# A change to a kernel

A Trainium2 kernel in raw Bass. Each change is traced through the code before it is run; then its result is given, and at the end why.

## The inputs

From the reference program:

~~~python
kernel_name = 'mk_gps_d1_gnn_r8_9fde68'
~~~

The reference program's inputs, by name, type and shape:

~~~text
x: float32 [6250, 256]
src: int32 [200000]
dst: int32 [200000]
edge_weight: float32 [200000]
L0_mix_W_qk: float32 [2, 256, 256]
L0_mix_b_qk: float32 [2, 256]
L0_mix_W_v: float32 [256, 256]
L0_mix_b_v: float32 [256]
L0_mix_gamma: float32 [256]
L0_mix_beta: float32 [256]
L0_ffn_router_w: float32 [8, 256]
L0_ffn_w1: float32 [8, 256, 256]
L0_ffn_b1: float32 [8, 256]
L0_ffn_w2: float32 [8, 256, 256]
L0_ffn_b2: float32 [8, 256]
~~~

## The kernel

This version passes the check below. Parts that the changes do not touch are left out, as marked.

~~~python
from contextlib import ExitStack
import concourse.bass as bass
from concourse import mybir
import numpy as np
F32 = mybir.dt.float32
BF16 = mybir.dt.bfloat16
I32 = mybir.dt.int32
U16 = mybir.dt.uint16
U32 = mybir.dt.uint32
ALU = mybir.AluOpType
ACT = mybir.ActivationFunctionType
AX = mybir.AxisListType
P = 128
N = 6250
D = 256
KC = D // P
E = 200000
NEXP = 8
NXT = (2 * N + NEXP * (P - 1)) // P
EPS = 1e-5
GT = 4
GROUP = GT * P
NG = N // GROUP
TAIL = N - NG * GROUP
NT = NG * GT + 1
NB = NT
NQ = 7
KG, GN, DN = 4, 3, 3
CB = KG + DN
SC = GN + DN
NCH = NQ * CB
LP, SP2 = 17, 15
REAL = (2 * LP,) * KG + (2 * SP2,) * DN
LAST_REAL = (30, 29, 29, 29) + (2 * SP2,) * DN
FULL = GN * P
HP = LP - LP // 2
COLS = KG * 2 * LP + DN * 2 * SP2
ET = NQ * COLS
TILES = (NQ - 1) * sum(REAL) + sum(LAST_REAL)
assert len(REAL) == len(LAST_REAL) == CB and TILES * P >= E and NCH <= P
assert NXT % 2 == 1 and NXT <= P
assert 0 < TAIL <= P and NG % 2 == 0 and NQ % 2 == 1
def groups(eng, step):
    for j in range(2):
        step(j, 0, j, [P] * GT)
    with eng.Fori(1, NG // 2) as pair:
        for j in range(2):
            step(pair * 2 + j, pair, j, [P] * GT)
    step(NG, NG // 2, 0, [TAIL])
class Stage:
    def __init__(self, nc, name):
        self.nc, self.name, self.ctx = nc, name, ExitStack()
    def __enter__(self):
        self.ctx.__enter__()
        return self
    def __exit__(self, *a):
        return self.ctx.__exit__(*a)
    def sb(self, name, shape, dt=F32):
        return self.ctx.enter_context(self.nc.sbuf_tensor(f"{self.name}_{name}", shape, dt))
    def ps(self, name, shape, dt=F32):
        return self.ctx.enter_context(self.nc.psum_tensor(f"{self.name}_{name}", shape, dt))
    def sem(self, name):
        return self.ctx.enter_context(self.nc.semaphore(f"{self.name}_{name}"))
def wait_then_pass(eng, sem, value, passed):
    if isinstance(value, int):
        if value > 0:
            eng.wait_ge(sem, value)
        return
    eng.wait_ge(sem, value)
    eng.sem_inc(passed, 1)
def node_view(dram, g, rows):
    if len(rows) == GT:
        return dram[bass.ds(g * GROUP, GROUP), :].rearrange("(s p) d -> p s d", p=P)
    return dram[g * GROUP:g * GROUP + rows[0], :]
def node_tiles(sb, g, rows):
    if len(rows) == GT:
        return sb[:, bass.ds(g * GT, GT), :]
    return sb[0:rows[0], g * GT, :]
# ... lines 79 to 85 stand in the diff
    assert NE % 2 == 0
    HALVES = 2 * CB
    HOTS = CB
    HOT_AT = 0
    HOT_STEPS = 4
    CHAIN_AT = HOT_AT + HOT_STEPS
    LINKS_A_STEP = 5
    CHAIN_STEPS = -(-LP // LINKS_A_STEP)
    BASE_AT = CHAIN_AT + CHAIN_STEPS
    OFF_AT = BASE_AT + 1
    SLOT_AT = OFF_AT + 1
    SLOT_STEPS = 4
    HALF_AT = SLOT_AT + SLOT_STEPS
    BIN_AT = HALF_AT + 2
    KEEP_AT = BIN_AT + 4
    MERGE_AT = KEEP_AT + 4 * (KG - 1) + 1
    LAST_AT = KEEP_AT + 4 * (CB - 1)
    assert LAST_AT < NB
    UNPACK_AT = LAST_AT + 3
    assert UNPACK_AT < NB
    LINKS = 1 + LP + KG + 5 + 3 + 2 + CB + 2 * KG + 6 + 4 * (GN + 1) + 1 + 4
    def __init__(self, nc, st, above, iota49, iota128, part, ident, low_i):
        self.nc, self.above, self.iota49, self.iota128, self.ident, self.low_i = nc, above, iota49, iota128, ident, low_i
        self.part = part
        NV, NE = self.NV, self.NE
        self.blk = st.sb("blk", [P, ET], BF16)
        self.idb = st.sb("idb", [P, ET], BF16)
        self.w1b = st.sb("w1b", [P, ET], BF16)
        self.w2b = st.sb("w2b", [P, ET], BF16)
        self.values = (self.idb, self.w1b, self.w2b)
        self.cmin = st.sb("cmin", [P, NCH])
        self.cmax = st.sb("cmax", [P, NCH])
        self.low = st.sb("low", [NCH, 1])
        self.high = st.sb("high", [NCH, 1])
        self.span = st.sb("span", [NCH, 1])
        self.ones = st.sb("ones", [P, P], BF16)
        self.lowb = st.sb("lowb", [P, NCH])
        self.onehot = st.sb("onehot", [P, LP, CB, NB, 2], BF16)
        RH = st.sb("RH", [P, 2 * HP * NV * NB * 2], BF16)
        self.R = RH[:, :].rearrange("p (j t v b h) -> p j t v b h", j=2, t=HP, v=NV, b=NB)
        BH = st.sb("BH", [P, (LP + 1) * CB * NB * 2], BF16)
        self.before = BH[:, :].rearrange("p (t c b h) -> p t c b h", t=LP + 1, c=CB, b=NB)
        self.start = st.sb("start", [P, CB, NB, 2], BF16)
        self.total = st.sb("total", [P, CB, NB], BF16)
        self.slot = st.sb("slot", [P, LP, CB, 2], BF16)
        self.wrap = st.sb("wrap", [P, LP, 2], BF16)
        self.offset = st.sb("offset", [P, KG + 1, NB])
        self.over = st.sb("over", [P, NB])
        self.offset_i = st.sb("offset_i", [P, KG, NB], I32)
        self.first_i = st.sb("first_i", [P, KG, NB], I32)
        self.tile_i = st.sb("tile_i", [P, KG, NB], I32)
        self.tile_of = st.sb("tile_of", [P, KG, NB], I32)
        self.mask = st.sb("mask", [P, KG, NB], I32)
        self.found = st.sb("found", [P, 3, KG, NB], I32)
        self.picked = st.sb("picked", [P, 3, KG, NB], I32)
        self.paired = st.sb("paired", [P, 3, 2, NB], I32)
        self.merged = st.sb("merged", [P, 3, GN + 1, NB], I32)
        self.most = st.sb("most", [P, 3 * NQ])
        SL = st.sb("SL", [P, 2 * HP * P * 2], BF16)
        self.SL = SL[:, :].rearrange("p (j t s h) -> p j t s h", j=2, t=HP, s=P)
        self.spare = SL[:, :].bitcast(F32)
        self.raw = st.sb("raw", [P, CB, NV, NB])
        self.ones_f = self.raw[0:NCH, 0:2, :, :].rearrange("p k v b -> p (k v b)")[:, 0:P]
        self.diag = self.raw[0:NCH, 0:2, :, :].rearrange("p k v b -> p (k v b)")[:, P:P + NCH]
        self.bits = [self.raw[:, :, v, :].bitcast(I32) for v in range(NV)]
        self.recb = st.sb("recb", [P, NB, NE], BF16)
        self.recd = st.sb("recd", [P, NB, DN])
        self.scale = st.sb("scale", [P, NB, SC])
        self.src_of = st.sb("src_of", [P, DN, NB], I32)
        self.dst_of = st.sb("dst_of", [P, DN, NB], I32)
        self.sign_of = st.sb("sign_of", [P, DN, NB], I32)
        self.weight_of = st.sb("weight_of", [P, DN, NB], I32)
        self.next_rows = st.sb("next_rows", [P, NB, GN], I32)
        self.iota128b = st.sb("iota128b", [P, P, 2], BF16)
        self.iota49b = st.sb("iota49b", [P, NB, 2], BF16)
        self.slots_of = self.iota128b
        self.blocks_of = self.iota49b
        self.held = self.values
        self.src_i = BH[:, 0:2 * ET].bitcast(I32)
        self.dst_i = BH[:, 2 * ET:4 * ET].bitcast(I32)
# ... lines 166 to 239 left out
    def all_gather(a):
        return a.rearrange("p (q c) -> p q c", q=NQ)[:, :, 0:KG * 2 * LP].rearrange("p q (k j) -> p q k j", k=KG)
    @staticmethod
    def all_dense(a):
        return a.rearrange("p (q c) -> p q c", q=NQ)[:, :, KG * 2 * LP:COLS].rearrange("p q (k j) -> p q k j", k=DN)
# ... lines 245 to 278 left out
    def dve_lists(self, dve, n):
# ... lines 280 to 284 left out
        if n < 3:
            of, a, b = ((self.all_gather, 0, KG), (self.all_dense, KG, CB))[n - 1]
            for to, what in ((self.cmin, ALU.min), (self.cmax, ALU.max)):
                self.link(dve, nc.vector.tensor_reduce(to[:, :].rearrange("p (q k) -> p q k", q=NQ)[:, :, a:b],
# ... lines 289 to 321 left out
    def dve_relate(self, dve):
# ... lines 323 to 327 left out
        lows = self.lowb[:, :].rearrange("p (q k) -> p q k", q=NQ)
        for of, a, b, width in ((self.all_gather, 0, KG, 2 * LP), (self.all_dense, KG, CB, 2 * SP2)):
            last = nc.vector.tensor_tensor(
                of(self.dst_f), of(self.dst_f),
                lows[:, :, a:b].rearrange("p q (k a) -> p q k a", a=1).to_broadcast([P, NQ, b - a, width]),
# ... lines 333 to 390 left out
    def dve_share(self, dve, q, n):
        nc, onehot, before = self.nc, self.onehot, self.before
# ... lines 393 to 425 left out
        if n == self.OFF_AT:
# ... lines 427 to 437 left out
            left = FULL if q + 1 < NQ else FULL - P
# ... lines 439 to 558 left out
def norm_stage(nc, x, W_k, b_k, src_t, dst_t, ew_t, xn_dram, xnT_dram, keyT, gmax, ident, bins):
# ... lines 560 to 562 left out
    with Stage(nc, "ln") as st:
# ... lines 564 to 593 left out
        PIECES = {3: [("list", 0), ("list", 1)], 4: [("list", 2), ("list", 3)], 5: [("list", 4)], 6: [("bin", 0)],
                  7: [("bin", 1)], 8: [("bin", 2)], 9: [("bin", 3)], 10: [("bin", 4)], 11: [("bin", 5)],
                  12: [("bin", 6), ("bin", 7)]}
        with nc.Block() as block:
# ... lines 598 to 629 left out
            def _(dve):
# ... lines 631 to 651 left out
                for g in range(NG + 1):
# ... lines 653 to 672 left out
                    for what, k in PIECES.get(g, []):
                        if what == "list":
# ... lines 675 to 768 left out
def mix_stage(nc, x, W_q, b_q, W_v, b_v, gamma, beta, xn_dram, h, h_in, keyT, gmax, ident, bins, wqbn):
    PB = 3
    U = 2 * NG + 1
    with Stage(nc, "mix") as st:
# ... lines 773 to 818 left out
        order = list(range(FIRST, NB))
        IN_SUMS = {u: [order.pop(0) for _ in range(2 if u % 2 and u > 1 else 1)] for u in range(U)}
        IN_CHAIN = [[order.pop(0) for _ in range(k)] for k in (0, 0, 3, 2)]
        assert sorted(sum(IN_SUMS.values(), []) + sum(IN_CHAIN, [])) == list(range(FIRST, NB))
# ... lines 823 to 1027 left out
def edge_stage(nc, xn_dram, xnT_dram, low_i, flag, h, h_in, ident, iota128, bins, wqbn, bias_parts, router_w, rwT, logits, hn_dram):
    with Stage(nc, "edge") as st:
# ... lines 1030 to 1033 left out
        bad = st.sb("bad", [1, 3])
        bad1 = st.sb("bad1", [1, 1])
        win = [bins.win0, st.sb("win1", [P, DN, D])]
        hots = st.sb("hots", [P, 2, NE // 2, P, 2], BF16)
        row_hots = st.sb("row_hots", [P, 2, DN, P])
        weighted = st.sb("weighted", [P, 2, SC, P])
        A = st.sb("A", [P, 2, DN, P])
        G = bins.G
        ap = [st.ps(f"ap{j}", [P, DN * P]) for j in range(2)]
        op = [st.ps(f"op{j}", [P, D]) for j in range(2)]
        mm = bins.mm
        LASTQ = NQ - 1
        HB = 4
        hnb = bins.spare[:, 0:HB * D].rearrange("p (j d) -> p j d", j=HB)
        at = HB * D
        hnT = bins.spare[:, at:at + 2 * D].rearrange("p (j k r) -> p j k r", j=2, k=KC)
        at += 2 * D
        rws = bins.spare[0:NEXP, at:at + D]
        at += D
        stats = bins.spare[:, at:at + 12].rearrange("p (j s) -> p j s", j=2)
        at += 12
        mv = bins.spare[:, at:at + 2 * HB].rearrange("p (j s) -> p j s", j=HB)
        at += 2 * HB
        std, rstd = (bins.spare[:, at + i * HB:at + (i + 1) * HB] for i in range(2))
        at += 2 * HB
        eps = bins.spare[:, at:at + 1]
        tp = (bins.bp[:, 0:D], bins.base[0][:, 0:D])
        scores = bins.base[1][:, 0:NT * NEXP].rearrange("p (t e) -> p t e", e=NEXP)
        win_in = bins.win_in
        xs, xs_in = bins.xs, [st.sem(f"xs_in{j}") for j in range(2)]
        split, bias_ready = st.sem("split"), st.sem("bias_ready")
        xnT_view = xnT_dram.rearrange("(c p) n -> p c n", p=P)
        mixes = [(q, b) for q in range(NQ) for b in bins.MIXES[q]]
        mix_number = {qb: i for i, qb in enumerate(mixes)}
        assert len(mixes) == NB
        flag_in = st.sem("flag_in")
        bounds = st.sem("bounds")
        c = st.sem("c")
        hot_done = st.sem("hot_done")
        weighted_done = bins.weighted_done
        gathered = bins.gathered
        a_done = st.sem("a_done")
        a_kept = st.sem("a_kept")
        stepped = st.sem("stepped")
        summed = st.sem("summed")
        rw_in = st.sem("rw_in")
        rw_turned = st.sem("rw_turned")
        rw_out = st.sem("rw_out")
        var_done = st.sem("var_done")
        std_done = st.sem("std_done")
        rstd_done = st.sem("rstd_done")
        hn_done = st.sem("hn_done")
        h_done = st.sem("h_done")
        turned = st.sem("turned")
        evacuated = st.sem("evacuated")
        scored = st.sem("scored")
        hn_out = [st.sem(f"hn_out{j}") for j in range(HB)]
        def rows_of(t):
            return TAIL if t == NT - 1 else P
        STEPS = NQ * NB
        with nc.Block() as block:
            @block.sync
            def _(sp):
                def load_windows(q):
                    for i in range(DN):
                        first = sp.value_load(low_i[0:1, q * CB + KG + i:q * CB + KG + i + 1], min_val=0, max_val=N - P)
                        sp.dma_start(win[q % 2][:, i, :], xn_dram[bass.ds(first, P), :]).then_inc(win_in[q % 2], 16)
                def load_xs(i):
                    if i >= len(mixes):
                        return
                    if i >= 2:
                        q, b = mixes[i - 2]
                        sp.wait_ge(stepped, q * NB + b + 1)
                    b = mixes[i][1]
                    r = rows_of(b)
                    sp.dma_start(xs[i % 2][:, :, 0:r], xnT_view[:, :, b * P:b * P + r]).then_inc(xs_in[i % 2], 16)
                load_windows(1)
                sp.wait_ge(bias_ready, 1)
                load_xs(0)
                load_xs(1)
# ... lines 1114 to 1129 stand in the diff
            def _(pool):
                for q in range(NQ):
                    if q > 0:
                        bins.pool_rows(pool, q)
                    for t in range(max(q * NB, AHEAD), (q + 1) * NB):
                        pool.wait_ge(stepped, t - AHEAD + 1)
                        bins.pool_gather(pool, xn_dram, t)
            @block.tensor
            def _(pe):
                def turn(t):
                    r = rows_of(t)
                    pe.wait_ge(hn_done, t + 1)
                    if t >= 2:
                        pe.wait_ge(evacuated, t - 1)
                    for k in range(KC):
                        last = transpose(nc, tp[t % 2][:, k * P:k * P + r], hnb[0:r, t % HB, k * P:(k + 1) * P], ident, r)
                    last.then_inc(turned, 1)
                def score(t):
                    r = rows_of(t)
                    pe.wait_ge(evacuated, t + 1)
                    for k in range(KC):
                        last = nc.tensor.matmul(scores[0:r, t, :], hnT[:, t % 2, k, 0:r], rwT[:, k, :],
                                                start=k == 0, stop=k == KC - 1)
                    last.then_inc(scored, 1)
                def route(b):
                    if b == 2:
                        pe.wait_ge(bins.decoded, NQ)
                        pe.wait_ge(rw_in, 16)
                        for k in range(KC):
                            last = nc.tensor.transpose(tp[0][:, k * NEXP:(k + 1) * NEXP], rws[:, k * P:(k + 1) * P],
                                                       ident[0:NEXP, 0:NEXP])
                        last.then_inc(rw_turned, 1)
                    if b == 5:
                        pe.wait_ge(rw_out, 1)
                    if b == 6:
                        pe.wait_ge(c, 4)
                    if 0 <= b - 5 < NT:
                        turn(b - 5)
                    if 0 <= b - 7 < NT:
                        score(b - 7)
                def products(q, b):
                    t = q * NB + b
                    j = t % 2
                    rb = t % AHEAD
                    pe.wait_ge(weighted_done, t + 1)
                    if t >= 2:
                        pe.wait_ge(a_kept, t - 1)
                    for i in range(DN):
                        last = nc.tensor.matmul(ap[j][:, i * P:(i + 1) * P], row_hots[:, j, i, :],
                                                weighted[:, j, GN + i, :], start=True, stop=True)
                    last.then_inc(a_done, 1)
                    if q + 1 < NQ:
                        bins.pe_share(pe, q + 1, b)
                    else:
                        route(b)
                    if t >= 2:
                        pe.wait_ge(summed, t - 1)
                    mixed = (q, b) in mix_number
                    if mixed:
                        i = mix_number[q, b]
                        if i == 0:
                            pe.wait_ge(bias_ready, 1)
                        pe.wait_ge(xs_in[i % 2], (i // 2 + 1) * 16)
                        for k in range(KC):
                            nc.tensor.matmul(op[j][:, :], xs[i % 2][:, k, :], wqbn[:, k, :], start=k == 0, stop=False)
                        nc.tensor.matmul(op[j][:, :], bins.ones[0:3, :], bias_parts[:, :], start=False, stop=False)
                    pe.wait_ge(gathered[rb], (t // AHEAD + 1) * 16 * GN)
                    for i in range(GN):
                        nc.tensor.matmul(op[j][:, :], weighted[:, j, i, :], G[rb][:, i, :], start=i == 0 and not mixed,
                                         stop=False)
                    pe.wait_ge(a_kept, t + 1)
                    for i in range(DN):
                        last = nc.tensor.matmul(op[j][:, :], A[:, j, i, :], win[q % 2][:, i, :], start=False,
                                                stop=i == DN - 1)
                    last.then_inc(stepped, 1)
                for q in range(NQ):
                    pe.wait_ge(win_in[q % 2], (q // 2 + 1) * 16 * DN)
                    for b in range(NB):
                        products(q, b)
                        if q + 1 == NQ and b == 0:
# ... lines 1210 to 1215 left out
            def _(act):
# ... lines 1217 to 1255 left out
                for q in range(NQ):
                    for b in range(NB):
                        if q + 1 < NQ:
# ... lines 1259 to 1262 left out
                        elif q + 1 < NQ:
                            weigh(q + 1, 0)
                        if q + 1 == NQ:
# ... lines 1266 to 1269 left out
            def _(dve):
# ... lines 1271 to 1307 left out
                def flag_chain():
# ... lines 1309 to 1314 left out
                    spans = mm[0:1, P:P + NCH].rearrange("p (q k) -> p q k", q=NQ)
# ... lines 1316 to 1323 left out
                def measure(t):
                    r = rows_of(t)
                    dve.wait_ge(summed, LASTQ * NB + t + 1)
# ... lines 1327 to 1341 left out
                def route(b):
                    if b == 0:
                        dve.wait_ge(bins.half_binned, NQ * bins.HALVES)
# ... lines 1345 to 1353 left out
                for q in range(NQ):
                    for b in range(NB):
# ... lines 1356 to 1359 left out
                        if q + 1 < NQ:
# ... lines 1361 to 1365 left out
                    if q + 1 < NQ:
                        bins.dve_decode(dve, q + 1)
                        one_hots(q + 1, 0)
                        if q + 2 == NQ:
                            nc.vector.tensor_reduce(most1[:, :], bins.most[:, :], AX.X, ALU.max).then_inc(flag_in, 1)
                    finish(q, NB - 2)
                    if q + 1 == NQ:
# ... lines 1373 to 1801 left out
def list_block(nc, place, token, target, order, number, iota128):
    T2 = (NT + 1) // 2
    PIECES = [(k, a, b) for k in range(2) for a, b in ((0, T2 // 2), (T2 // 2, T2))]
    with Stage(nc, "list") as st:
# ... lines 1806 to 2174 left out
def edge_tiles(a, fill, spare_value=None):
    tiles = np.concatenate([a, fill.astype(a.dtype)]).reshape(TILES, P)
    columns, at = [], 0
    for q in range(NQ):
        for k, real in enumerate(REAL if q + 1 < NQ else LAST_REAL):
# ... lines 2180 to 2205 left out
~~~

## The check

Each version is built for the chip and then run in the instruction-level simulator with its race detector on. The run must end, and the outputs must be finite and agree with the reference within bounds. A version can fail by a data race, a semaphore race, a deadlock, NaN or inf, wrong values, a read of memory that it has not written, or a refusal by the build. The simulator fills memory that was never written with NaN and refuses most reads of bytes that still belong to an earlier tile.

## Change 1, to the kernel above

~~~diff
--- before.py
+++ after.py
@@ -79,7 +79,7 @@
 class Bins:
     NV = 3
     AHEAD = 5
-    MIXES = [[t for t in range(NB) if 1 + t % (NQ - 1) == q] for q in range(NQ)]
+    MIXES = [list(range(NB)) if q + 1 == NQ else [] for q in range(NQ)]
     ID, TOP, REST = range(3)
     FARTHEST = 254
     NE = SC
@@ -1114,16 +1114,15 @@
                 for q in range(2, NQ):
                     sp.wait_ge(stepped, (q - 1) * NB)
                     load_windows(q)
-                    for b in bins.MIXES[q - 1]:
-                        load_xs(mix_number[q - 1, b] + 2)
                 sp.wait_ge(bins.half_binned, NQ * bins.HALVES)
                 sp.dma_start(rws, router_w).then_inc(rw_in, 16)
+                for i in range(2, 6):
+                    load_xs(i)
                 for t in range(NT):
                     r = rows_of(t)
+                    load_xs(t + 6)
                     sp.wait_ge(hn_done, t + 1)
                     sp.dma_start(hn_dram[t * P:t * P + r, :], hnb[0:r, t % HB, :]).then_inc(hn_out[t % HB], 16)
-                    if t in bins.MIXES[LASTQ]:
-                        load_xs(mix_number[LASTQ, t] + 2)
                 for j in range(HB):
                     sp.wait_ge(hn_out[j], 16 * len(range(j, NT, HB)))
             @block.gpsimd
~~~

### Trace

1. The diff, hunk by hunk.
   - `MIXES` becomes empty for q = 0..5 and `list(range(NB))` for q = 6. It feeds `mixes`, `mix_number`, `load_xs`, `products`, and any unseen user of `bins.MIXES`.
   - On the sync queue, the `load_xs(mix_number[q - 1, b] + 2)` calls inside `for q in range(2, NQ)` go.
   - After the `rws` load, `load_xs(2..5)` is added; in the t loop `load_xs(t + 6)` comes before `wait_ge(hn_done, t + 1)`, and the trailing `load_xs` goes. Touched: `xs[0..1]`, `xs_in[0..1]`, `stepped`, `hn_done`.

2. Constants. GROUP = 512, NG = 12, TAIL = 6250 - 6144 = 106, NT = 49, NB = 49, NQ = 7. Old list: q = 1 + t % 6, so every t once; new list: q = 6 for every t. `assert len(mixes) == NB` gives 49 = 49. `mix_number[6, b] = b`. The class-body comprehension `list(range(NB)) if q + 1 == NQ else []` uses only module globals and q, so it evaluates.

3. Is every load issued once, in order? `load_xs(0)`, `load_xs(1)`, then 2..5, then t + 6 for t = 0..48, that is 6..54; 49..54 return at `if i >= len(mixes)`. All 49 come once. PE waits `xs_in[i % 2] >= (i // 2 + 1) * 16`; i = 48 wants 400 on `xs_in[0]`, which has 25 loads. The counts match.

4. Is the slot guarded? `load_xs(i)` waits `stepped >= 6 * 49 + (i - 2) + 1` before writing `xs[i % 2]`. `stepped` rises on the last matmul of product i - 2, after its mix matmuls. Matmuls complete in program order, so the reads are over. Two loads on one semaphore are also separated: load i waits for product i - 2, which itself waited for load i - 2's full count. No intermediate count can be mistaken.

5. Could the sync queue block on itself? `load_xs(2..5)` waits for `stepped` 295..298, before `hn_dram` stores start. Product (6, 3) must finish without any store. At iteration t, `load_xs(t + 6)` waits for `stepped >= 294 + t + 5`, product b = t + 4, before storing tile t. Does product t + 4 need store t? `hnb` has HB = 4 slots, so tile t + 4's normalized write needs `hn_out[t % 4]` of store t, but product t + 4 itself comes before that write.

6. PE's own order must be followed. In `products(6, b)`, `route(b)` precedes the sums; `turn(b - 5)` waits `hn_done >= b - 4`. For b = t + 4: turn(t - 1) needs `hn_done >= t`, hence tile t - 1 written, which needs store t - 5. Iteration t has been reached, so stores 0..t - 1 are issued. `score(t - 3)` needs evacuated t - 2, from turn t - 3. `summed >= 294 + t + 4 - 1` needs product t + 2 evacuated by vector or another engine.

7. Does the engine that evacuates get stuck on `hn_out` first? `summed` for product t + 3 might come behind a normalization on the same queue. For product t + 4, `a_kept >= 298 + t + 1` and `weighted_done` are needed from step t + 4. If normalization of tile t + 4 stood ahead of them it would need store t; but `measure(u)` waits `summed >= 294 + u + 1`, which requires product u done. Tile t + 4 cannot precede product t + 4 on any queue that product t + 4 waits on, as that would already have blocked. So normalizing tiles reached before product t + 4 are at most t + 3, needing store t - 1 and earlier, all issued.

8. The `rws` load: `route(2)` waits `rw_in >= 16`. It is issued before `load_xs(2)`, which waits product (6, 0). `rws` only waits `half_binned >= 7 * HALVES`, reached in pass 5's share. Product (6, 2) needs load 2 after product (6, 0): no cycle. Product (6, 3) passes route(3) with nothing from stores. Its b = 2 `decoded` wait is unchanged.

9. Window loads: q = 2..6 wait only `stepped`; formerly loads of pass q - 1 stood between them. Removing them leaves `load_windows(q)` its own guard `(q - 1) * NB`. The removed `stepped` waits guarded only `xs`.

10. Memory lifetime: do `xs`' bytes alias something reused in pass 6? `xs = bins.xs`, whose allocation is not printed. The former last-pass mixes b = 5, 11, ..., 47 already used it through that pass, so no reuse there is consistent with the old schedule.

11. `wqbn` and `bias_parts` are now read through all of pass 6. Old mixes also ran to (6, 47). `bias_ready` is waited at i = 0. `bins.ones[0:3, :]` likewise was read in pass 6.

12. Sums: old `op` accumulations included x's term only for one q per b; the new ones do so at q = 6 for each b. `start=k == 0` opens the group, gather has `start=i == 0 and not mixed`. For b = 48, xs holds 106 new columns and stale columns 106..127 from load 46; those are finite and affect only output rows beyond TAIL. Old load 48 had the same partial form. Does an unseen reader use MIXES to evacuate differently? The printed code does not show one.

13. Everything traced closes. The riskiest access is `load_xs(t + 6)` placed before the store of tile t; the wait on product t + 4, with `turn(t - 1)` its farthest need, closes it. Forecast: the version runs and agrees.

Verdict before the run: it passes the check (chance of passing: 83 in 100).

### Result

The version passed the check. It also gave the right result on a Trainium2 chip.

## Why change 1 passed

A near version deadlocked:

~~~text
DeadlockException: Deadlock detected!
simulate(): machine quiescent with 39 timeline(s) still parked — deadlock:
  Core 0: PE waits for SP, SP waits for DVE, DVE waits for PE.
  The program has branches, so an instruction said to be still to come may never run.
  Core 0: PE is stuck at I-11720 (Matmult, kernel.py:1194): edge_xs_in0 (Sem162) is 16 and must be >= 32. SP I-2413 (DMACopy, kernel.py:110
~~~

From that version to this one:

~~~diff
--- before.py
+++ after.py
@@ -1115,14 +1115,13 @@
                     sp.wait_ge(stepped, (q - 1) * NB)
                     load_windows(q)
-                    for b in bins.MIXES[q - 1]:
-                        load_xs(mix_number[q - 1, b] + 2)
                 sp.wait_ge(bins.half_binned, NQ * bins.HALVES)
                 sp.dma_start(rws, router_w).then_inc(rw_in, 16)
+                for i in range(2, 6):
+                    load_xs(i)
                 for t in range(NT):
                     r = rows_of(t)
+                    load_xs(t + 6)
                     sp.wait_ge(hn_done, t + 1)
                     sp.dma_start(hn_dram[t * P:t * P + r, :], hnb[0:r, t % HB, :]).then_inc(hn_out[t % HB], 16)
-                    if t in bins.MIXES[LASTQ]:
-                        load_xs(mix_number[LASTQ, t] + 2)
                 for j in range(HB):
                     sp.wait_ge(hn_out[j], 16 * len(range(j, NT, HB)))
~~~

The weak place is the cycle between `xs` loads and `hn_done` on the in-order sync queue. With all mixes in the last pass, product (6, b) needs load b.

In the near version load b + 2 followed `sp.wait_ge(hn_done, t + 1)` with t = b. Only loads 0 and 1 were issued before `hn_done` reached 1. Product (6, 2) wants `xs_in[0]` at 32 and the message shows 16: PE waits for SP, SP for DVE (`hn_done`: PE had passed `route(2)`'s wait on `rw_in`, so SP was past the `rws` load, and the next wait there is `hn_done`), DVE for PE. So the first tile's normalization, or work ahead of it on DVE's queue, must need more products; which one stands in left-out lines.

This version issues loads up to t + 6 before waiting for `hn_done` t + 1. The printed code bounds the lag: `products(6, t + 5)` calls `route`, whose `turn(t)` waits for `hn_done` t + 1 before that product's mix matmuls. PE therefore already demands tile t with products only up to t + 4 complete. Load t + 6 waits just for product t + 4, and load t + 7, the first behind the wait, is two products beyond turn(t).

The rule is in the code: no load may stand behind a wait that needs its consumer. The old spacing protected the original: last-pass mixes were 5, 11, ..., 47, and 5 and 11 were loaded earlier.

The trace in hindsight. Step 12's "Old load 48" holds only if it means the load of tile 48, which was old load 8, in pass 1; old load number 48 was tile 47, with all 128 columns. Step 6 comes nearest to the deciding fact with "`turn(b - 5)` waits `hn_done >= b - 4`"; step 5 counts the `stepped` values 295 to 298 rightly.

The trace asks whether product t + 4 needs store t, and closes on turn(t - 1). It never asks the question the near version failed: whether `hn_done` t + 1 needs load t + 7, the first load behind that wait. turn(t) in product t + 5 answers it.

Step 7's vector order, step 8's "reached in pass 5's share" and step 10's allocation of `xs` rest on left-out lines. The result settles these, and step 12's doubt about an unseen reader of `MIXES`, for this version.

To carry over. When loads move into a loop that also waits for a later stage's result on one in-order queue, find how many consumer steps that result needs and check that the loads for all of them are issued before the wait.
